# A change to a kernel

A Trainium2 kernel in raw Bass. Each change is traced through the code before it is run; then its result is given, and at the end why.

## The inputs

From the reference program:

~~~python
kernel_name = 'mk_gps_d1_gnn_r8_853ba5'
~~~

The reference program's inputs, by name, type and shape:

~~~text
x: float32 [12500, 256]
src: int32 [200000]
dst: int32 [200000]
L0_gnn_w1: float32 [256, 256]
L0_gnn_b1: float32 [256]
L0_gnn_gamma: float32 [256]
L0_gnn_beta: float32 [256]
L0_gnn_w2: float32 [256, 256]
L0_gnn_b2: float32 [256]
L0_gnn_w_gcn: float32 [256, 256]
L0_gnn_b_gcn: float32 [256]
L0_mix_wq: float32 [256, 256]
L0_mix_bq: float32 [256]
L0_mix_wk: float32 [256, 256]
L0_mix_bk: float32 [256]
L0_mix_wv: float32 [256, 256]
L0_mix_bv: float32 [256]
L0_mix_wo: float32 [256, 256]
L0_mix_bo: float32 [256]
L0_ffn_W_gat: float32 [256, 16]
L0_ffn_att_src: float32 [4, 4]
L0_ffn_att_dst: float32 [4, 4]
L0_ffn_b_gat: float32 [16]
L0_ffn_ln_gamma: float32 [16]
L0_ffn_ln_beta: float32 [16]
L0_ffn_W1: float32 [4, 256, 512]
L0_ffn_b1: float32 [4, 512]
L0_ffn_W2: float32 [4, 512, 256]
L0_ffn_b2: float32 [4, 256]
L0_ffn_edge_index: int32 [2, 131072]
~~~

## The kernel

This version passes the check below. Parts that the changes do not touch are left out, as marked.

~~~python
from contextlib import ExitStack, nullcontext
import concourse.bass as bass
from concourse import mybir
F32 = mybir.dt.float32
I32 = mybir.dt.int32
U32 = mybir.dt.uint32
U16 = mybir.dt.uint16
BF16 = mybir.dt.bfloat16
ALU = mybir.AluOpType
ACT = mybir.ActivationFunctionType
AX = mybir.AxisListType
N = 12500
D = 256
P = 128
TN = 125
NT = N // TN
SUB = 4
BN = SUB * TN
NB = N // BN
# ... lines 20 to 22 left out
E_GCN, GCN_P = 200000, 125
# ... lines 24 to 31 left out
UNIT_GCN = 1
S_GCN = steps_for(E_GCN, UNIT_GCN)
G_GCN = -(-S_GCN // P)
NE, FF = 4, 512
# ... lines 36 to 38 left out
GW = GH * NE
ROW = GW + GH
TROW = ROW + GH
SELF = 1 << 14
HALF = E_GAT // P
GC = -(-(E_GAT + N) // P)
# ... lines 45 to 50 stand in the diff
        body(i * 2 + 1, i, 1)
    if NB % 2:
        body(NB - 1, NB // 2, 0)
class Mem:
# ... lines 55 to 67 left out
    def sb(self, name, shape, dt=F32):
        return self.ctx.enter_context(self.nc.sbuf_tensor(name, shape, dt))
    def ps(self, name, shape, dt=F32):
        return self.ctx.enter_context(self.nc.psum_tensor(name, shape, dt))
    def sem(self, name):
        self.sems.append(self.nc.alloc_semaphore(name))
        return self.sems[-1]
    def gather_sem(self, name):
        self.kept.append(self.nc.alloc_semaphore(name))
        return self.kept[-1]
    def dram(self, name, shape, dt=F32):
        return self.nc.dram_tensor(name, shape, dt).ap()
def constants(nc, m, K):
    K.ident = m.sb("ident", [P, P])
    K.ones = m.sb("ones", [P, P])
    K.before = m.sb("before", [P, P])
    K.iota = m.sb("iota", [P, P])
    K.iota_h = m.sb("iota_h", [P, P], BF16)
    K.head = m.sb("head", [P, P])
    K.part = m.sb("part", [P, 1])
# ... lines 88 to 90 left out
    with nc.Block() as block:
        @block.gpsimd
        def _(pool):
            pool.memset(K.ident[:], 0.0).then_inc(q_s, 1)
            pool.memset(K.ones[:], 1.0).then_inc(q_s, 1)
            pool.memset(K.before[:], 0.0).then_inc(q_s, 1)
            pool.iota(iota_i[:], [[1, P]], base=0, channel_multiplier=0).then_inc(q_s, 1)
            pool.iota(part_i[:], [[1, 1]], base=0, channel_multiplier=1).then_inc(q_s, 1)
# ... lines 99 to 111 left out
        def _(dve):
            dve.wait_ge(q_s, 5)
            dve.tensor_copy(K.iota[:], iota_i[:]).then_inc(v_s, 1)
            dve.tensor_copy(K.iota_h[:], iota_i[:]).then_inc(v_s, 1)
# ... lines 116 to 122 left out
def places(nc, K, tag, n_part, cols, tile_h, cnt_all, base, place, unsorted=None):
    with ExitStack() as ctx:
# ... lines 125 to 137 left out
        with nc.Block() as block:
            @block.vector
            def _(dve):
                with where(dve, unsorted):
# ... lines 142 to 156 left out
                    def mark(t, e):
                        dve.tensor_scalar(eq[q, e], tile_h[q], K.iota[q, bass.ds(t, 1)], None,
                                          ALU.is_equal).then_inc(marked, 1)
# ... lines 160 to 198 left out
class Scatter:
    def __init__(self, m, tag, pairs, n_part, place, pay):
        self.pairs, self.q, self.place, self.pay = pairs, slice(0, n_part), place, pay
        self.at = m.sb(tag + "_at", [P, HALVES, BATCH], U32)
# ... lines 203 to 205 left out
    def run(self, pool, first, rounds):
        q = self.q
        def one(i, h):
            c = (i + first) * (BATCH * HALVES) + h * BATCH
            pool.tensor_copy(self.at[q, h], self.place[q, bass.ds(c, BATCH)]).then_inc(self.staged, 1)
# ... lines 211 to 233 left out
def load_edges(nc, m, K, A):
    K.unsorted = m.sb("unsorted", [1, 1], I32)
    K.gcn_pay = m.sb("gcn_pay", [P, GCN_C, 2], I32)
    K.gcn_tile = m.sb("gcn_tile", [P, GCN_C], BF16)
    K.gcn_node = m.sb("gcn_node", [P, GCN_C], BF16)
    with ExitStack() as ctx:
# ... lines 240 to 244 left out
        after = m.sb("after", [P, 1], I32)
# ... lines 246 to 252 left out
        with nc.Block() as block:
# ... lines 254 to 276 left out
            def _(dve):
# ... lines 278 to 286 left out
                done(dve.tensor_copy(K.gcn_tile[0:c], ti[0:c]))
                done(dve.scalar_tensor_tensor(K.gcn_node[0:c], ti[0:c], -float(TN), raw[0:c, 1], ALU.mult, ALU.add))
# ... lines 289 to 300 left out
def first_half(nc, K, A):
    HB = 16
    rounds = GCN_C // HB
    each = rounds // NB
    c = GCN_P
    with ExitStack() as ctx:
        m = Mem(nc, ctx)
        w1T = m.sb("w1T", [P, KC, D])
        w2 = m.sb("w2", [P, KC, D])
        wgT = m.sb("wgT", [P, KC, D])
# ... lines 311 to 319 stand in the diff
        st6 = m.sb("a_st6", [P, 2, SUB, 6])
# ... lines 321 to 328 stand in the diff
        pb = m.ps("a_pb", [P, 512])
        (w_s, both_s, numbered, node_s, tile_s, used, st_s, mv_s, eps_s, root_s, rec_s, xn_s, turned, xnT_s, h_s, hT_s,
         stat_s, deg_s, v) = (m.sem("a_" + s) for s in (
             "w", "both", "numbered", "node", "tile", "used", "st", "mv", "eps", "root", "rec", "xn", "turned", "xnT",
             "h", "hT", "stat", "deg", "v"))
        x_in = [m.sem(f"a_x_in{s}") for s in range(3)]
        stored = [m.sem(f"a_stored{s}") for s in range(2)]
        q = slice(0, TN)
        def hT(k):
            return K.acc[:].rearrange("p (k j) f -> p k (j f)", j=SUB)[:, k, 0:KC * BN].rearrange("p (c n) -> p c n", c=KC)
        with nc.Block() as block:
            @block.sync
            def _(sp):
# ... lines 342 to 348 left out
                with nc.allow_non_contiguous_dma(reason="biases"):
                    for t, a in ((b1c, A.b1), (b2c, A.b2)):
# ... lines 351 to 361 left out
            def _(pe):
                def degrees(r):
# ... lines 364 to 370 stand in the diff
                    pe.wait_ge(xn_s, (k + 1) * SUB)
                    if k:
                        pe.wait_ge(xnT_s, k * KC)
                    for ch in range(KC):
                        for j in range(SUB):
                            mm = pe.transpose(ptr[:, ch, j * TN:(j + 1) * TN], xn[q, k % 2, j, ch * P:(ch + 1) * P],
                                              K.ident[q, q])
# ... lines 378 to 400 left out
                mm.then_inc(both_s, 1)
                pe.wait_ge(numbered, 1 + KC)
# ... lines 403 to 409 stand in the diff
                def root(k):
                    act.wait_ge(eps_s, k + 1)
# ... lines 412 to 414 left out
                for k in range(NB):
# ... lines 416 to 421 left out
                        act.wait_ge(turned, k * KC + ch + 1)
                        act.copy(xnT[:, k % 2, ch], ptr[:, ch, 0:BN]).then_inc(xnT_s, 1)
# ... lines 424 to 440 stand in the diff
                    for j in range(SUB):
                        dve.bn_stats(st6[q, s, j], xin[q, k % 3, j]).then_inc(st_s, 1)
# ... lines 443 to 461 left out
                dve.tensor_copy(number, K.iota_h[:, 0:TN].unsqueeze(2).to_broadcast([P, TN, HB])).then_inc(numbered, 1)
# ... lines 463 to 478 left out
                dve.wait_ge(w_s, 16 * 5)
# ... lines 480 to 488 stand in the diff
                dve.wait_ge(both_s, 2)
# ... lines 490 to 496 stand in the diff
def table_rows(nc, K, A):
    with ExitStack() as ctx:
# ... lines 499 to 504 left out
        px = m.ps("r_px", [P, 2, SUB, D])
# ... lines 506 to 508 left out
        q = slice(0, TN)
        G = G_GCN
        wide = P * UNIT_GCN
# ... lines 512 to 525 left out
        cols = m.sb("t_cols", [P, 2, 2, P])
        ptr = m.ps("t_ptr", [P, 2, 4, P])
        t_s, split, turned, used, tile_s = (m.sem("t_" + s) for s in ("v", "split", "turned", "used", "tile"))
        fetched = m.gather_sem("t_fetched")
        TABLE = 16 + G
        at = [4 + g for g in range(G)]
        def hT(k):
            return K.acc[:].rearrange("p (k j) f -> p k (j f)", j=SUB)[:, k, 0:KC * BN].rearrange("p (c n) -> p c n", c=KC)
        with nc.Block() as block:
            @block.sync
            def _(sp):
# ... lines 537 to 539 left out
                for k in range(NB):
                    if k == 1:
                        sp.wait_ge(t_s, TABLE)
                        with nc.allow_non_contiguous_dma(reason="a small table"):
                            sp.dma_start(K.gcn_td.rearrange("(g p) -> p g", p=P), tile_i[:]).then_inc(tile_s, 16)
                    if k == 3:
                        sp.wait_ge(tile_s, 16)
                        sp.dma_start(K.gcn_tiles[:], K.gcn_td.rearrange("(a s) -> a s", a=1)).then_inc(tile_s, 16)
# ... lines 548 to 551 left out
                sp.wait_ge(tile_s, 32)
# ... lines 553 to 583 left out
            def _(act):
# ... lines 585 to 593 left out
                def rows(k):
# ... lines 595 to 604 left out
            def _(dve):
# ... lines 606 to 647 left out
                def split_up(g):
# ... lines 649 to 652 left out
                    dve.tensor_copy(cols[:, s, 0], pair[:, g, :, 0]).then_inc(split, 1)
                    dve.tensor_scalar(cols[:, s, 1], pair[:, g, :, 1], node0[:, g:g + 1], None, ALU.subtract).then_inc(split, 1)
# ... lines 655 to 658 left out
                for k in range(NB):
                    for a in range(2):
                        two = slice(2 * a, 2 * a + 2)
# ... lines 662 to 664 left out
                        dve.tensor_tensor(tmp[q, k % 2, two], px[q, k % 2, two],
                                          K.b_both[q].unsqueeze(1).to_broadcast([TN, 2, D]), ALU.add).then_inc(tmp_s, 1)
                    if k + 1 in at:
                        split_up(at.index(k + 1))
                    if k - 1 in at:
                        take(at.index(k - 1))
# ... lines 671 to 674 left out
SLOTS = S_GCN // 2
def gather_mix(nc, K, A):
    RING, HB = 4, 16
# ... lines 678 to 684 stand in the diff
        area = m.sb("m_area", [P, 9148])
        def part(at, size, shape=None, **kw):
            view = area[:, at:at + size]
            return view.rearrange(shape, **kw) if shape else view
# ... lines 689 to 708 left out
        tile_i = part(1024, 1024).bitcast(I32)
        tile_h = part(2048, 512).bitcast(BF16)
# ... lines 711 to 717 stand in the diff
        heads = m.sb("m_heads", [P, KC, P])
        rn = m.sb("m_rn", [P, 2, SUB, 8])
        cnt2, upto, ends, tot = (m.sb("m_" + s, [P, NT]) for s in ("cnt2", "upto", "ends", "tot"))
        pa = m.ps("m_pa", [P, 512])
        pb = m.ps("m_pb", [P, 512])
        pc = m.ps("m_pc", [P, 512])
# ... lines 724 to 727 left out
        (raw_s, id_s, node_s, tile_s, used, last_s, lastp) = (m.sem("d_" + s) for s in (
            "raw", "id", "node", "tile", "used", "last", "lastp"))
        in_n, out_q, in_q, in_x, out_x = ([m.sem(f"m_{x}{s}") for s in range(2)] for x in (
            "in_n", "out_q", "in_q", "in_x", "out_x"))
        half = GAT_C // HB
        X = [K.so_x[:, b] for b in range(2)]
        raw = X[1].bitcast(I32).rearrange("p (a c) -> p a c", a=2)
        loops = X[0][:, HALF:2 * HALF].bitcast(I32)
        own = K.so_own[:]
# ... lines 737 to 739 left out
        pt = m.ps("so_pt", [P, 4, P])
        loaded, made, v, turned, copied, listed, back, sign_s = (m.sem("so_" + x) for x in (
            "loaded", "made", "v", "turned", "copied", "listed", "back", "sign"))
        q = slice(0, TN)
# ... lines 744 to 752 left out
        K.goes, K.opens, K.cut = (flat[:, 4 * HALF - (i + 1) * GC:4 * HALF - i * GC] for i in range(3))
        K.gat_src = own[:, 0:GC].bitcast(U32)
        with nc.Block() as block:
            @block.gpsimd
            def _(pool):
                pool.iota(loops, [[-1, HALF]], base=E_GAT - 1, channel_multiplier=-HALF).then_inc(made, 1)
                pool.iota(odd[:], [[1, 1]], base=0, channel_multiplier=1).then_inc(made, 1)
                for g in range(S_GCN // 4):
                    if g >= RING:
                        pool.wait_ge(mm_s, 2 * (g - RING + 1))
                    for j in range(4):
                        pool.indirect_dma_start(out=rows[:, g % RING, j], out_offset=None, in_=K.table,
                                                in_offset=bass.IndirectOffsetOnAxis(
                                                    ap=K.gcn_srcT[:, 4 * g + j:4 * g + j + 1], axis=0)
                                                ).then_inc(got[g % RING], 16)
            @block.sync
            def _(sp):
# ... lines 770 to 773 left out
                sp.dma_start(bv, A.bv.rearrange("(a c o) -> a c o", a=1, c=KC).to_broadcast([P, KC, P])).then_inc(w_s, 16)
# ... lines 775 to 818 left out
            def _(pe):
                def gathered(p):
                    g, j = divmod(p, 2)
                    if j == 0:
                        pe.wait_ge(hot_s, g + 1)
                        pe.wait_ge(got[g % RING], 64 * (g // RING + 1))
# ... lines 825 to 831 stand in the diff
                    n = k * KC + o
                    if o == 0:
# ... lines 834 to 837 left out
                    for c in range(KC):
                        mm = pe.matmul(pa[:, 0:BN], wq[:, c, o * P:(o + 1) * P], xnT[:, k % 2, c], start=c == 0, stop=c == KC - 1)
# ... lines 840 to 858 left out
                def middle(i):
                    if i == 4:
                        pe.wait_ge(mid_s, 9)
                        for c in range(KC):
                            pe.transpose(pa[:, c * P:(c + 1) * P], kvm[:, c], K.ident[:])
# ... lines 864 to 872 left out
                def second(k, r):
# ... lines 874 to 884 left out
                    if r == 2:
                        pe.wait_ge(r_s, 2 * (k + 1))
                        for j in range(SUB):
                            mm = pe.transpose(pa[0:8, j * TN:(j + 1) * TN], rn[q, s, j], K.ident[q, q])
                        mm.then_inc(rT_s, 1)
                    if r in (3, 4):
                        c = r - 3
                        pe.wait_ge(rc_s, k + 1)
                        pe.matmul((pb, pa)[c][:, 0:BN], heads[0:8, c], rnT[0:8], start=True, stop=True).then_inc(b_s, 1)
# ... lines 894 to 903 left out
                def degrees(i):
                    r, b0 = divmod(4 * i, HB)
                    if b0 == 0:
# ... lines 907 to 913 stand in the diff
                def turner():
                    def turn(src, h):
                        if h[0]:
                            pe.wait_ge(copied, h[0])
                        for g in range(4):
                            mm = pe.transpose(pt[:, g], src[:, (h[1] * 4 + g) * P:(h[1] * 4 + g + 1) * P], K.ident[:])
# ... lines 920 to 955 left out
                order = turner()
                for p in range(SLOTS):
                    gathered(p)
                    k, r = divmod(p - MIX1, W1)
                    if 0 <= k < NB:
                        if r in (0, 2):
                            project_q(k, r // 2)
                        elif r in (3, 5, 7, 9):
                            project_kv(k, (r - 3) // 2)
                        elif r in (6, 8, 10, 12):
# ... lines 966 to 971 left out
                        degrees(p - HIST - W3)
# ... lines 973 to 978 stand in the diff
            def _(act):
                def q_parts(k, o):
# ... lines 981 to 985 left out
                    act.activation(qe[:, o], pa[:, 0:BN], ACT.Relu, bias=bq[:, 1, o:o + 1], scale=-1.0).then_inc(qe_s, 1)
                    if k >= 2:
                        act.wait_ge(out_q[k % 2], 16 * (k // 2))
                    act.activation(qf[:, k % 2, o], pa[:, 0:BN], ACT.Relu, bias=bq[:, 0, o:o + 1]).then_inc(qr_s, 1)
# ... lines 990 to 1002 left out
                def second(k):
# ... lines 1004 to 1006 left out
                    act.copy(rnT[0:8], pa[0:8, 0:BN]).then_inc(rc_s, 1)
# ... lines 1008 to 1053 left out
                order = copier()
                for p in range(SLOTS):
                    k, r = divmod(p - MIX1, W1)
                    if 0 <= k < NB:
                        if r in (0, 2):
                            q_parts(k, r // 2)
                        elif r in (3, 5, 7, 9):
# ... lines 1061 to 1064 left out
                    if p % 2 == 0:
                        next(order, None)
# ... lines 1067 to 1081 stand in the diff
                        if p or b:
                            dve.wait_ge(add_s, 2 * p + b)
                        dve.tensor_tensor(a, a, ps[q, p % 4, b], ALU.add).then_inc(add_s, 1)
# ... lines 1085 to 1092 left out
                def middle(i):
# ... lines 1094 to 1100 left out
                    if i == 2:
# ... lines 1102 to 1107 left out
                        dve.tensor_tensor(zc[:], mask[:], kvs[:, :, P:P + 1].to_broadcast([P, KC, 8]), ALU.mult).then_inc(mid_s, 1)
                    if i == 5:
                        dve.wait_ge(midp_s, 1)
                        dve.tensor_copy(kvT.rearrange("p c e -> p (c e)"), pa[:, 0:KC * P]).then_inc(mid_s, 1)
                        dve.tensor_copy(heads[0:8].rearrange("p c e -> p (c e)"), pb[0:8, 0:KC * P]).then_inc(mid_s, 1)
                    if i == 7:
                        dve.wait_ge(midp_s, 2)
                        dve.tensor_copy(kvw.rearrange("p c o -> p (c o)"), pa[:]).then_inc(mid_s, 1)
                def second(k, r):
# ... lines 1117 to 1125 left out
                    if r in (4, 5):
# ... lines 1127 to 1130 left out
                        dve.tensor_tensor(qs[:, c], qT[:, s, c], (pb, pa)[c][:, 0:BN], ALU.mult).then_inc(qs_s, 1)
# ... lines 1132 to 1137 left out
                        dve.tensor_tensor(two, two, (pb, pc)[a][q].rearrange("p (j f) -> p j f", j=2), ALU.add).then_inc(x_s, 1)
                def degrees(i):
# ... lines 1140 to 1151 stand in the diff
                        dve.tensor_scalar(tile_i, raw_d, 1.0 / TN, 0.5 / TN - 0.5, ALU.mult, ALU.add).then_inc(id_s, 1)
                        dve.wait_ge(id_s, 1)
                    if i == 1:
                        dve.tensor_copy(tile_h, tile_i).then_inc(id_s, 1)
                        dve.scalar_tensor_tensor(node_h, tile_i, -float(TN), raw_d, ALU.mult, ALU.add).then_inc(id_s, 1)
                    if i == 2:
                        dve.tensor_copy(number[:], K.iota_h[:, q].unsqueeze(2).to_broadcast([P, TN, HB])).then_inc(id_s, 1)
# ... lines 1159 to 1242 left out
                def lists():
# ... lines 1244 to 1271 left out
                    then(dve.tensor_scalar(K.opens, K.goes, -1.0, 1.0, ALU.mult, ALU.add))
                    yield
# ... lines 1274 to 1288 stand in the diff
                            q_sum(k, r // 2)
                        elif r in (4, 6, 8, 10):
# ... lines 1291 to 1298 left out
                    if p % 2 == 0:
                        next(order, None)
# ... lines 1301 to 1316 stand in the diff
                dve.wait_ge(last_s, 7)
                dve.wait_ge(one_s, 4)
                dve.tensor_tensor(K.gat_last[q], upto[q], ends[q], ALU.add).then_inc(last_s, 1)
def second_norm(nc, K, A):
    with ExitStack() as ctx:
# ... lines 1322 to 1334 left out
        ptr = m.ps("c_ptr", [P, 2, KC, 512])
        ph = m.ps("c_ph", [P, 2, 512])
        S = {n: m.sem("c_" + n) for n in (
            "w", "x1", "st", "mv", "eps", "root", "rec", "xf", "turned", "xfT", "h", "h_sb", "prod", "row", "trow", "out", "pass")}
# ... lines 1339 to 1341 left out
        with nc.Block() as block:
            @block.sync
            def _(sp):
                sp.dma_start(wg[:], A.W_gat.rearrange("(c p) o -> p c o", p=P)).then_inc(S["w"], 16)
                for n, a in enumerate((A.att_src, A.att_dst)):
                    sp.dma_start(att[:, n], a.rearrange("(o h) e -> o (h e)", o=1).to_broadcast([P, GW])
# ... lines 1348 to 1378 left out
            def _(dve):
# ... lines 1380 to 1417 left out
                shape = [TN, NT, GW]
# ... lines 1419 to 1467 left out
        self.b2 = m.sb("f_b2", [P, NE, D])
# ... lines 1469 to 1480 left out
def gat_experts(nc, K, A):
    W = 102
    chunks = GC // W
    at_block = [3, 5, 8, 10, 12, 15, 17, 19]
    with ExitStack() as ctx:
        m = Mem(nc, ctx)
        X = K.expert
        rows = m.sb("n_rows", [P, 3, W, TROW])
# ... lines 1489 to 1501 left out
        py = m.ps("p_py", [P, 2, 2, 512])
        head_s, v, exp_s, max_s, eaten, zeroed = (m.sem("n_" + s) for s in ("head", "v", "exp", "max", "eaten", "zeroed"))
        w_s, up_s, hh_s, down_s, xb_s, ob_s = (m.sem("p_" + s) for s in ("w", "up", "hh", "down", "xb", "ob"))
# ... lines 1505 to 1511 left out
        with nc.Block() as block:
# ... lines 1513 to 1526 left out
            def _(sp):
# ... lines 1528 to 1540 left out
                for e in range(NE):
                    sp.dma_start(X.w1[:, e], A.W1[e].rearrange("(c p) o -> p c o", p=P)).then_inc(w_s, 16)
                    sp.dma_start(X.w2[:, e], A.W2[e].rearrange("(c p) o -> p c o", p=P)).then_inc(w_s, 16)
                    sp.dma_start(X.b2[:, e], A.b2f[e:e + 1].to_broadcast([P, D])).then_inc(w_s, 16)
# ... lines 1545 to 1559 left out
                for s in range(2):
                    sp.wait_ge(stored[s], 16 * ((chunks + 1 - s) // 2))
                    sp.wait_ge(kept[s], 32 * ((EARLY + 1 - s) // 2))
                sp.wait_ge(zeroed, 17)
            @block.tensor
            def _(pe):
# ... lines 1566 to 1572 left out
                def down(k, e):
# ... lines 1574 to 1576 left out
                    for j in range(SUB):
                        X.down(pe, py, e, j).then_inc(down_s, 1)
# ... lines 1579 to 1586 left out
            def _(dve):
# ... lines 1588 to 1635 left out
                def take(k, e):
# ... lines 1637 to 1646 left out
                    for a in range(2):
                        pair = slice(2 * a, 2 * a + 2)
                        dve.wait_ge(down_s, (k * NE + e) * SUB + 2 * a + 2)
# ... lines 1650 to 1670 left out
            def _(act):
                def gelu(k, e):
                    if k or e >= 2:
                        act.wait_ge(down_s, (k * NE + e - 1) * SUB)
                    for o in range(MC):
                        act.wait_ge(up_s, k * (NE * MC) + e * MC + o + 1)
                        act.activation(X.hh[:, e % 2, o], ph[:, o, 0:BN], ACT.Gelu, bias=X.b1[:, e, o:o + 1]).then_inc(hh_s, 1)
# ... lines 1678 to 1692 left out
def gat_finish(nc, K):
    with ExitStack() as ctx:
# ... lines 1695 to 1704 left out
        part = m.sb("f_part", [P, 2, ROW])
# ... lines 1706 to 1710 left out
        with nc.Block() as block:
# ... lines 1712 to 1726 left out
            def _(pe):
# ... lines 1728 to 1732 left out
                pe.transpose(pb[:, 1], mx[r, 0:P], K.ident[r, r]).then_inc(turned, 1)
# ... lines 1734 to 1740 left out
            def _(dve):
# ... lines 1742 to 1766 left out
                for a, t in enumerate((carry[:, 0], row[:, 0:ROW])):
                    step(dve.tensor_tensor(part[:, a, 0:GW].rearrange("p (h e) -> p h e", h=GH),
                                           t[:, 0:GW].rearrange("p (h e) -> p h e", h=GH),
                                           two[:, a].unsqueeze(2).to_broadcast([P, GH, NE]), ALU.mult), wait=False)
                    step(dve.tensor_tensor(part[:, a, GW:ROW], t[:, GW:ROW], two[:, a], ALU.mult), wait=a == 1)
# ... lines 1772 to 1782 stand in the diff
        X = K.expert
        row = m.sb("e_row", [P, 3, GW])
# ... lines 1785 to 1791 left out
        ob = m.sb("z_ob", [P, RING, SUB, NE, D])
        part = m.sb("z_part", [P, RING, SUB, D])
        y = m.sb("z_y", [P, 2, SUB, D])
        ph = m.ps("z_ph", [P, MC, 512])
        py = m.ps("z_py", [P, 2, 2, 512])
        row_s, v, root, ex = (m.sem("e_" + s) for s in ("row", "v", "root", "exp"))
        gated, up_s, hh_s, down_s, y_s, part_s, sum_s = (m.sem("z_" + s) for s in (
            "gated", "up", "hh", "down", "y", "part", "sum"))
        in_o = [m.sem(f"z_in_o{s}") for s in range(RING)]
        out_o = [m.sem(f"z_out_o{s}") for s in range(RING)]
        in_x = [m.sem(f"z_in_x{s}") for s in range(2)]
        in_y = [m.sem(f"z_in_y{s}") for s in range(2)]
        out_y = [m.sem(f"z_out_y{s}") for s in range(2)]
        q = slice(0, TN)
        NY, NO = NE * SUB * 2, (NE - 1) * SUB
        with nc.Block() as block:
            @block.sync
            def _(sp):
                def out_rows(k):
                    return A.out[k * BN:(k + 1) * BN].rearrange("(j p) f -> p j f", p=TN)
                def load_late(i):
                    s = i % 2
                    if i >= 2:
                        sp.wait_ge(up_s, (i - 1) * NE * MC)
                    sp.dma_start(X.xfT[:, s], K.xfT_d[late[i]]).then_inc(in_x[s], 16)
                    if i >= 2:
                        sp.wait_ge(out_y[s], 32 * (i // 2))
                    rows_in_two(sp, y[:, s], K.x1_d[late[i]], in_y[s])
                def load_early(i):
                    s = i % RING
                    if i >= RING:
                        sp.wait_ge(sum_s, (i - RING + 1) * NO)
                    rows_in_two(sp, ob[:, s], K.o_d[ready[i]], in_o[s])
                def store_late(i):
                    sp.wait_ge(y_s, (i + 1) * NY)
                    rows_in_two(sp, out_rows(late[i]), y[:, i % 2], out_y[i % 2])
                def store_early(i):
                    sp.wait_ge(sum_s, (i + 1) * NO)
# ... lines 1830 to 1850 stand in the diff
                    sp.wait_ge(out_o[s], 32 * ((len(ready) + RING - 1 - s) // RING))
            @block.tensor
            def _(pe):
# ... lines 1854 to 1859 left out
                def down(i, e):
                    n = i * NE + e
                    pe.wait_ge(hh_s, (n + 1) * MC)
                    if n >= 2:
                        pe.wait_ge(y_s, (n - 1) * 2 * SUB)
                    for j in range(SUB):
                        X.down(pe, py, e, j).then_inc(down_s, 1)
                for i in range(len(late)):
# ... lines 1868 to 1874 left out
            def _(act):
                def gelu(i, e):
                    n = i * NE + e
                    if n >= 2:
                        act.wait_ge(down_s, (n - 1) * SUB)
                    for o in range(MC):
                        act.wait_ge(up_s, n * MC + o + 1)
                        act.activation(X.hh[:, e % 2, o], ph[:, o, 0:BN], ACT.Gelu, bias=X.b1[:, e, o:o + 1]).then_inc(hh_s, 1)
                def first_part(i):
                    s = i % RING
                    act.wait_ge(in_o[s], 32 * (i // RING + 1))
                    if i >= RING:
                        act.wait_ge(out_o[s], 32 * (i // RING))
                    for j in range(SUB):
                        t = ready[i] * SUB + j
                        act.activation(part[q, s, j], ob[q, s, j, 0], ACT.Copy, scale=K.gate[q, t, 0:1]).then_inc(part_s, 1)
                act.wait_ge(v, 10)
# ... lines 1892 to 1907 stand in the diff
                def step(ins):
                    n[0] += 1
                    ins.then_inc(v, 1)
                    dve.wait_ge(v, n[0])
                def wide(ap, width=GW):
                    return ap.unsqueeze(2).to_broadcast([TN, NT, width])
                def param(r):
                    return row[q, r].unsqueeze(1).to_broadcast([TN, NT, GW])
# ... lines 1916 to 1918 left out
                step(dve.tensor_tensor(agg[q].rearrange("p t (h e) -> p t h e", h=GH),
                                       K.gsum[q, :, 0:GW].rearrange("p t (h e) -> p t h e", h=GH),
                                       den[q].unsqueeze(3).to_broadcast([TN, NT, GH, NE]), ALU.mult))
# ... lines 1922 to 1924 left out
                step(dve.tensor_tensor(agg[q], agg[q], wide(st[q, 0]), ALU.subtract))
# ... lines 1926 to 1930 left out
                step(dve.tensor_tensor(agg[q], agg[q], wide(st[q, 1]), ALU.mult))
# ... lines 1932 to 1947 left out
                step(dve.tensor_tensor(sc[q], sc[q], wide(st[q, 2], NE), ALU.subtract))
                dve.sem_inc(root, 1)
                dve.wait_ge(ex, 1)
                step(dve.tensor_tensor(sc[q], sc[q], rank[q], ALU.mult))
                step(dve.tensor_reduce(st[q, 3], sc[q], AX.X, ALU.add))
# ... lines 1953 to 1975 stand in the diff
                    for e in range(1, NE):
                        for j in range(SUB):
                            g = K.gate[q, ready[i] * SUB + j, e:e + 1]
                            if e > 1:
# ... lines 1980 to 1990 stand in the diff
        class K:
            pass
        K.gcn_pairs = m.dram("gcn_pairs", [E_GCN + P, 2], I32)
        K.xnT_d = m.dram("xnT_d", [NB, P, KC, BN])
        K.qT_d = m.dram("qT_d", [NB, P, KC, BN])
        K.xfT_d = m.dram("xfT_d", [NB, P, KC, BN])
        K.pre_d = m.dram("pre_d", [NB, TN, SUB, D])
        K.x1_d = m.dram("x1_d", [NB, TN, SUB, D])
        K.table = m.dram("table", [N, D])
        K.gtab = m.dram("gtab", [N, TROW])
        K.gout = m.dram("gout", [LIST + P, TROW])
        K.o_d = m.dram("o_d", [EARLY, TN, SUB, NE, D])
        K.list_d = m.dram("list_d", [2 * E_GAT])
        K.gcn_td = m.dram("gcn_td", [G_GCN * P], I32)
        constants(nc, m, K)
        K.dinv = m.sb("dinv", [P, NT])
        K.gat_last = m.sb("gat_last", [P, NT], U32)
        K.gat_head = m.sb("gat_head", [P, 2], U32)
        K.whole = m.sb("gat_whole", [P, 1])
        K.so_x = m.sb("so_x", [P, 2, 2 * HALF])
        K.so_own = m.sb("so_own", [P, GC])
        with ExitStack() as c1:
# ... lines 2013 to 2015 left out
            K.gcn_tiles = m1.sb("gcn_tiles", [1, G_GCN * P], I32)
# ... lines 2017 to 2025 left out
                    K.degree = m6.sb("degree", [P, NT])
# ... lines 2027 to 2036 left out
        K.gsum = m.sb("gsum", [P, NT, TROW])
        K.expert = Expert(m)
# ... lines 2039 to 2043 left out
        K.gate = m.sb("gate", [P, NT, NE])
# ... lines 2045 to 2073 left out
~~~

## The check

Each version is built for the chip and then run in the instruction-level simulator with its race detector on. The run must end, and the outputs must be finite and agree with the reference within bounds. A version can fail by a data race, a semaphore race, a deadlock, NaN or inf, wrong values, a read of memory that it has not written, or a refusal by the build. The simulator fills memory that was never written with NaN and refuses most reads of bytes that still belong to an earlier tile. The race detector takes semaphore waits and drains, with what follows from them, as order. Queue order serves between TensorE's matmuls and transposes, except in the row-tile case below; on another engine it does not order a compute instruction's write after an earlier compute instruction's read, whatever the distance. It also counts as data races, when nothing orders them, two engines on one PSUM bank and 32-partition quadrant, reads included; two matmuls from different row tiles of one tiling mode into one bank and quadrant; and two Pool instructions in which different Q7 cores both read or both write the same 16 partitions, the cores being counted from each operand's start partition. A wait on an engine's compute instruction covers its earlier compute instructions. Most reads of SBUF or PSUM bytes last written under another tensor's name are refused, padding included.

## Change 1, to the kernel above

~~~diff
--- before.py
+++ after.py
@@ -45,6 +45,7 @@
 LIST = P * GC
 LOW, TOP = 10, 17
 EARLY = 21
+HEAD = 2
 def blocks(eng, body):
     with eng.Fori(0, NB // 2) as i:
         body(i * 2, i, 0)
@@ -311,9 +312,9 @@
         b1c = m.sb("b1c", [P, KC])
         b2c = m.sb("b2c", [P, KC])
         b2r = m.sb("b2r", [P, KC, P])
-        on, ot, number = (t[:, 0:n * HB // 2].bitcast(BF16).rearrange("p (s n b) -> p s n b", s=k, b=HB) for t, n, k in (
-            (K.so_x[:, 0], 2 * TN, 2), (K.so_x[:, 1], 2 * NT, 2), (K.so_own, TN, 1)))
-        number = number[:, 0]
+        on = K.so_x[:, 0, 0:TN * HB].bitcast(BF16).rearrange("p (s n b) -> p s n b", s=2, b=HB)
+        ot = K.so_x[:, 1, 0:NT * HB].bitcast(BF16).rearrange("p (s b n) -> p s b n", s=2, b=HB)
+        number = K.so_own[:, 0:TN * HB // 2].bitcast(BF16).rearrange("p (n b) -> p n b", b=HB)
         xin = m.sb("a_xin", [P, 3, SUB, D])
         xn = m.sb("a_xn", [P, 2, SUB, D])
         xnT = m.sb("a_xnT", [P, 2, KC, BN])
@@ -321,8 +322,9 @@
         mv = m.sb("a_mv", [P, 2, SUB, 2])
         rs = m.sb("a_rs", [P, 2, SUB, 2])
         stats = m.sb("a_stats", [P, KC, NB, 6])
+        by_tile = m.sb("a_by_tile", [P, TN])
         deg = m.sb("a_deg", [P, NT])
-        pdeg = m.ps("a_pdeg", [P, NT])
+        pdeg = m.ps("a_pdeg", [P, 2, P])
         ptr = m.ps("a_ptr", [P, KC, 512])
         ph = m.ps("a_ph", [P, KC, 512])
         pw = m.ps("a_pw", [P, 512])
@@ -364,7 +366,7 @@
                     pe.wait_ge(node_s, r + 1)
                     pe.wait_ge(tile_s, r + 1)
                     for b in range(HB):
-                        mm = pe.matmul(pdeg[q], on[0:c, r % 2, :, b], ot[0:c, r % 2, :, b], start=r == 0 and b == 0,
+                        mm = pe.matmul(pdeg[0:NT, 0, q], ot[0:c, r % 2, b], on[0:c, r % 2, :, b], start=r == 0 and b == 0,
                                        stop=r == rounds - 1 and b == HB - 1)
                     mm.then_inc(used, 1)
                 def turn(k):
@@ -403,7 +405,9 @@
                 for a in range(KC):
                     mm = pe.matmul(pb[:, 0:D], b2r[:, a], wgT[:, a], start=a == 0, stop=a == KC - 1)
                 mm.then_inc(both_s, 1)
-                pe.wait_ge(deg_s, 2)
+                pe.wait_ge(deg_s, 1)
+                pe.transpose(pdeg[q, 1, 0:NT], by_tile[0:NT], K.ident[0:NT, 0:NT]).then_inc(both_s, 1)
+                pe.wait_ge(deg_s, 3)
                 pe.matmul(pb[:, D:D + NT], K.ones[q], K.degree[q], start=True, stop=True).then_inc(both_s, 1)
             @block.scalar
             def _(act):
@@ -424,17 +428,19 @@
                     for o in range(KC):
                         act.wait_ge(h_s, k * KC + o + 1)
                         act.activation(hT(k)[:, o], ph[:, o, 0:BN], ACT.Identity, bias=b1c[:, o:o + 1]).then_inc(hT_s, 1)
-                act.wait_ge(deg_s, 1)
+                act.wait_ge(deg_s, 2)
                 act.activation(deg[q], deg[q], ACT.Sqrt).then_inc(root_s, 1)
             @block.vector
             def _(dve):
                 def onehot(r):
                     if r >= 2:
                         dve.wait_ge(used, r - 1)
-                    for out, ids, width, sem in ((on, K.gcn_node, TN, node_s), (ot, K.gcn_tile, NT, tile_s)):
-                        dve.tensor_tensor(out[0:c, r % 2], number[0:c, 0:width],
-                                          ids[0:c, r * HB:(r + 1) * HB].unsqueeze(1).to_broadcast([c, width, HB]),
-                                          ALU.is_equal).then_inc(sem, 1)
+                    cols = slice(r * HB, (r + 1) * HB)
+                    dve.tensor_tensor(on[0:c, r % 2], number[0:c], K.gcn_node[0:c, cols].unsqueeze(1).to_broadcast([c, TN, HB]),
+                                      ALU.is_equal).then_inc(node_s, 1)
+                    wide = [c, HB, NT]
+                    dve.tensor_tensor(ot[0:c, r % 2], K.iota_h[0:c, 0:NT].unsqueeze(1).to_broadcast(wide),
+                                      K.gcn_tile[0:c, cols].unsqueeze(2).to_broadcast(wide), ALU.is_equal).then_inc(tile_s, 1)
                 def statistics(k):
                     s = k % 2
                     dve.wait_ge(x_in[k % 3], 32 * (k // 3 + 1))
@@ -480,9 +486,11 @@
                 for a in range(KC):
                     dve.tensor_scalar(b2r[:, a], K.ones[:], b2c[:, a:a + 1], None, ALU.mult).then_inc(numbered, 1)
                 dve.wait_ge(used, rounds)
-                dve.tensor_scalar(deg[q], pdeg[q], 1.0, None, ALU.add).then_inc(deg_s, 1)
-                dve.tensor_copy(K.degree[q], pdeg[q]).then_inc(deg_s, 1)
+                dve.tensor_copy(by_tile[0:NT], pdeg[0:NT, 0, q]).then_inc(deg_s, 1)
                 of_h(NB - 1)
+                dve.wait_ge(both_s, 3)
+                dve.tensor_scalar(deg[q], pdeg[q, 1, 0:NT], 1.0, None, ALU.add).then_inc(deg_s, 1)
+                dve.tensor_copy(K.degree[q], pdeg[q, 1, 0:NT]).then_inc(deg_s, 1)
                 dve.wait_ge(stat_s, NB * KC)
                 for o in range(KC):
                     dve.bn_aggr(K.hmv[:, o], stats[:, o].rearrange("p n s -> p (n s)")).then_inc(v, 1)
@@ -490,7 +498,7 @@
                 dve.tensor_copy(K.both[:].rearrange("p c f -> p (c f)"), pw[:]).then_inc(v, 1)
                 dve.wait_ge(root_s, NB + 1)
                 dve.reciprocal(K.dinv[q], deg[q]).then_inc(v, 1)
-                dve.wait_ge(both_s, 3)
+                dve.wait_ge(both_s, 4)
                 dve.tensor_copy(K.b_both[:], pb[:, 0:D]).then_inc(v, 1)
                 dve.tensor_copy(K.cnt[:], pb[:, D:D + NT]).then_inc(v, 1)
                 dve.wait_ge(v, KC + 4)
@@ -678,7 +686,7 @@
     with ExitStack() as ctx:
         m = Mem(nc, ctx)
         rows = m.sb("g_rows", [P, RING, 4, D])
-        hot = m.sb("g_hot", [P, 3, 4, TN])
+        hot = m.sb("g_hot", [P, 4, 4, TN])
         ps = m.ps("g_ps", [P, 4, 2, D])
         hot_s, mm_s, add_s = (m.sem("g_" + s) for s in ("hot", "mm", "add"))
         got = [m.gather_sem(f"g_got{h}") for h in range(RING)]
@@ -711,7 +719,8 @@
         node_h = part(2560, 512).bitcast(BF16)
         number = part(3072, 1000).bitcast(BF16).rearrange("p (n b) -> p n b", b=HB)
         on = part(4072, 2000).bitcast(BF16).rearrange("p (s n b) -> p s n b", s=2, b=HB)
-        ot = part(6072, 1600).bitcast(BF16).rearrange("p (s n b) -> p s n b", s=2, b=HB)
+        ot = part(6072, 1600).bitcast(BF16).rearrange("p (s b n) -> p s b n", s=2, b=HB)
+        by_tile = part(7672, TN)
         bq = m.sb("m_bq", [P, 2, KC])
         mask = m.sb("m_mask", [P, KC, 8])
         zc = m.sb("m_zc", [P, KC, 8])
@@ -825,7 +834,7 @@
                     if p >= 4:
                         pe.wait_ge(add_s, 2 * p - 6)
                     for b in range(2):
-                        mm = pe.matmul(ps[q, p % 4, b], hot[:, g % 3, 2 * j + b], rows[:, g % RING, 2 * j + b],
+                        mm = pe.matmul(ps[q, p % 4, b], hot[:, g % 4, 2 * j + b], rows[:, g % RING, 2 * j + b],
                                        start=True, stop=True, skip_group_check=True)
                     mm.then_inc(mm_s, 1)
                 def project_q(k, o):
@@ -907,7 +916,7 @@
                         pe.wait_ge(node_s, r + 1)
                         pe.wait_ge(tile_s, r + 1)
                     for b in range(b0, b0 + 4):
-                        mm = pe.matmul(pa[q, 0:NT], on[:, r % 2, :, b], ot[:, r % 2, :, b], start=r == 0 and b == 0,
+                        mm = pe.matmul(pa[0:NT, q], ot[:, r % 2, b], on[:, r % 2, :, b], start=r == 0 and b == 0,
                                        stop=r == half - 1 and b == HB - 1)
                     if b0 + 4 == HB:
                         mm.then_inc(used, 1)
@@ -973,6 +982,8 @@
                     if p % 2 == 0:
                         next(order, None)
                 pe.wait_ge(last_s, 1)
+                pe.transpose(pa[q, 0:NT], by_tile[0:NT], K.ident[0:NT, 0:NT]).then_inc(lastp, 1)
+                pe.wait_ge(last_s, 2)
                 pe.matmul(pb[:, 0:NT], K.ones[q], cnt2[q], start=True, stop=True).then_inc(lastp, 1)
                 pe.matmul(pc[q, 0:NT], K.before[q, q], cnt2[q], start=True, stop=True).then_inc(lastp, 1)
             @block.scalar
@@ -1067,15 +1078,18 @@
             @block.vector
             def _(dve):
                 def build(g):
-                    if g >= 3:
-                        dve.wait_ge(mm_s, 2 * (g - 2))
+                    if g >= 4:
+                        dve.wait_ge(mm_s, 2 * (g - 3))
                     shape = [P, 4, TN]
-                    dve.tensor_tensor(hot[:, g % 3], K.iota[:, q].unsqueeze(1).to_broadcast(shape),
+                    dve.tensor_tensor(hot[:, g % 4], K.iota[:, q].unsqueeze(1).to_broadcast(shape),
                                       K.gcn_dstT[:, 4 * g:4 * g + 4].unsqueeze(2).to_broadcast(shape), ALU.is_equal
                                       ).then_inc(hot_s, 1)
-                def add(p):
-                    tiles = [dve.value_load(K.gcn_tiles[0:1, 2 * p + b:2 * p + b + 1], min_val=0, max_val=NT - 1)
-                             for b in range(2)]
+                def tiles_of(g):
+                    _, four = nc.values_load_multi_w_load_instructions(
+                        K.gcn_tiles[0:1, 4 * g:4 * g + 4], [mybir.EngineType.DVE], min_val=0, max_val=NT - 1,
+                        skip_runtime_bounds_check_because="written above as min(count, NT - 1), and a count is not negative")
+                    return four
+                def add(p, tiles):
                     dve.wait_ge(mm_s, p + 1)
                     for b in range(2):
                         a = K.acc[q, bass.ds(tiles[b], 1), :].rearrange("p a f -> p (a f)")
@@ -1140,12 +1154,16 @@
                     r, at = divmod(i, W3)
                     if at > 1:
                         return
-                    out, ids, width, sem = ((on, node_h, TN, node_s), (ot, tile_h, NT, tile_s))[at]
+                    cols = slice(r * HB, (r + 1) * HB)
                     if r >= 2:
                         dve.wait_ge(used, r - 1)
-                    dve.tensor_tensor(out[:, r % 2], number[:, 0:width],
-                                      ids[:, r * HB:(r + 1) * HB].unsqueeze(1).to_broadcast([P, width, HB]),
-                                      ALU.is_equal).then_inc(sem, 1)
+                    if at == 0:
+                        dve.tensor_tensor(on[:, r % 2], number, node_h[:, cols].unsqueeze(1).to_broadcast([P, TN, HB]),
+                                          ALU.is_equal).then_inc(node_s, 1)
+                    else:
+                        wide = [P, HB, NT]
+                        dve.tensor_tensor(ot[:, r % 2], K.iota_h[:, 0:NT].unsqueeze(1).to_broadcast(wide),
+                                          tile_h[:, cols].unsqueeze(2).to_broadcast(wide), ALU.is_equal).then_inc(tile_s, 1)
                 def numbers(i):
                     if i == 0:
                         dve.wait_ge(raw_s, 16)
@@ -1274,15 +1292,18 @@
                     then(dve.tensor_scalar(K.cut, K.goes, -1.0, BIG, ALU.add, ALU.mult))
                 order, after = sorter(), lists()
                 build(0)
+                build(1)
                 dve.memset(ve[:, :, :, P:P + 1], 1.0).then_inc(one_s, 1)
                 dve.wait_ge(w_s, 16 * 9)
                 dve.tensor_scalar(bq[:, 1], bq[:, 0], -1.0, None, ALU.mult).then_inc(one_s, 1)
                 dve.tensor_tensor(b_out[0:1, 0], b_out[0:1, 0], b_out[0:1, 1], ALU.add).then_inc(one_s, 1)
                 dve.memset(K.gat_last[:], 0).then_inc(one_s, 1)
                 for p in range(SLOTS):
-                    if p % 2 == 0 and p // 2 + 1 < S_GCN // 4:
-                        build(p // 2 + 1)
-                    add(p)
+                    if p % 2 == 0:
+                        tiles = tiles_of(p // 2)
+                        if p // 2 + 2 < S_GCN // 4:
+                            build(p // 2 + 2)
+                    add(p, tiles[p % 2 * 2:p % 2 * 2 + 2])
                     k, r = divmod(p - MIX1, W1)
                     if 0 <= k < NB:
                         if r in (1, 3):
@@ -1301,16 +1322,18 @@
                     if p >= HIST - 40 and p % 2 == 1:
                         next(after, None)
                 dve.wait_ge(used, half)
+                dve.tensor_copy(by_tile[0:NT], pa[0:NT, q]).then_inc(last_s, 1)
+                dve.wait_ge(lastp, 1)
                 dve.tensor_copy(cnt2[q], pa[q, 0:NT]).then_inc(last_s, 1)
-                dve.wait_ge(lastp, 2)
-                dve.wait_ge(last_s, 1)
+                dve.wait_ge(lastp, 3)
+                dve.wait_ge(last_s, 2)
                 dve.tensor_copy(tot[:], pb[:, 0:NT]).then_inc(last_s, 1)
                 dve.tensor_tensor(upto[q], cnt2[q], pc[q, 0:NT], ALU.add).then_inc(last_s, 1)
-                dve.wait_ge(last_s, 3)
+                dve.wait_ge(last_s, 4)
                 dve.tensor_tensor_scan(ends[:], tot[:], tot[:], 0.0, ALU.add, ALU.bypass).then_inc(last_s, 1)
-                dve.wait_ge(last_s, 4)
+                dve.wait_ge(last_s, 5)
                 dve.tensor_tensor(ends[:], ends[:], tot[:], ALU.subtract).then_inc(last_s, 1)
-                dve.wait_ge(last_s, 5)
+                dve.wait_ge(last_s, 6)
                 dve.tensor_tensor(upto[q], upto[q], ends[q], ALU.add).then_inc(last_s, 1)
                 dve.wait_ge(last_s, 6)
                 dve.tensor_scalar(ends[:], K.iota[:, 0:NT], float(TN), K.part[:], ALU.mult, ALU.add).then_inc(last_s, 1)
@@ -1772,11 +1795,13 @@
                 step(dve.tensor_tensor(new[:, 0:ROW], part[:, 0], part[:, 1], ALU.add))
                 assert n[0] == 19
 def finale(nc, K, A):
-    late = list(range(EARLY, NB))
-    order = []
-    for i, k in enumerate(late):
-        order += [k] + list(range(EARLY * i // len(late), EARLY * (i + 1) // len(late)))
-    ready = [k for k in order if k < EARLY]
+    late, ready = list(range(EARLY, NB)), list(range(EARLY))
+    parts = len(late) * NE
+    ahead = [HEAD + (EARLY - HEAD) * (n + 1) // parts for n in range(parts)]
+    order = [("ready", i) for i in range(HEAD if parts else EARLY)]
+    for n in range(parts):
+        order.append(("late", n))
+        order += [("ready", i) for i in range(ahead[n - 1] if n else HEAD, ahead[n])]
     RING = 3
     with ExitStack() as ctx:
         m = Mem(nc, ctx)
@@ -1830,21 +1855,21 @@
                     rows_in_two(sp, out_rows(ready[i]), part[:, i % RING], out_o[i % RING])
                 for n, a in enumerate((A.b_gat, A.ln_gamma, A.ln_beta)):
                     sp.dma_start(row[:, n], a.rearrange("(a o) -> a o", a=1).to_broadcast([P, GW])).then_inc(row_s, 16)
-                load_late(0)
+                if late:
+                    load_late(0)
                 for i in range(RING):
                     load_early(i)
-                load_late(1)
-                for k in order:
-                    if k in late:
-                        i = late.index(k)
-                        store_late(i)
-                        if i + 2 < len(late):
-                            load_late(i + 2)
-                    else:
-                        i = ready.index(k)
+                if late:
+                    load_late(1)
+                for kind, i in order:
+                    if kind == "ready":
                         store_early(i)
                         if i + RING < len(ready):
                             load_early(i + RING)
+                    elif i % NE == NE - 1:
+                        store_late(i // NE)
+                        if i // NE + 2 < len(late):
+                            load_late(i // NE + 2)
                 for s in range(2):
                     sp.wait_ge(out_y[s], 32 * ((len(late) + 1 - s) // 2))
                 for s in range(RING):
@@ -1892,16 +1917,14 @@
                 act.activation(st[q, 1], st[q, 1], ACT.Sqrt).then_inc(root, 1)
                 act.wait_ge(root, 2)
                 act.activation(sc[q], sc[q], ACT.Exp).then_inc(ex, 1)
-                gelu(0, 0)
-                gelu(0, 1)
+                for n in range(min(2, parts)):
+                    gelu(0, n)
                 act.wait_ge(gated, 1)
-                for k in order:
-                    if k in late:
-                        i = late.index(k)
-                        for e in range(2 if i == 0 else 0, NE):
-                            gelu(i, e)
-                    else:
-                        first_part(ready.index(k))
+                for kind, i in order:
+                    if kind == "ready":
+                        first_part(i)
+                    elif 2 <= i + 1 < parts:
+                        gelu((i + 1) // NE, (i + 1) % NE)
             @block.vector
             def _(dve):
                 n = [0]
@@ -1953,23 +1976,23 @@
                 step(dve.reciprocal(st[q, 3], st[q, 3]))
                 step(dve.tensor_tensor(K.gate[q], sc[q], wide(st[q, 3], NE), ALU.mult))
                 dve.sem_inc(gated, 1)
-                def weigh_late(i):
+                def weigh_late(i, e):
                     s = i % 2
-                    dve.wait_ge(in_y[s], 32 * (i // 2 + 1))
-                    for e in range(NE):
-                        n0 = i * NY + e * (2 * SUB)
-                        for j in range(SUB):
-                            g = K.gate[q, late[i] * SUB + j, e:e + 1]
-                            if n0:
-                                dve.wait_ge(y_s, n0 - SUB + j + 1)
-                            dve.scalar_tensor_tensor(y[q, s, j], X.b2[q, e], g, y[q, s, j], ALU.mult, ALU.add).then_inc(y_s, 1)
-                        for j in range(SUB):
-                            g = K.gate[q, late[i] * SUB + j, e:e + 1]
-                            if j % 2 == 0:
-                                dve.wait_ge(down_s, (i * NE + e) * SUB + j + 2)
-                            dve.wait_ge(y_s, n0 + j + 1)
-                            dve.scalar_tensor_tensor(y[q, s, j], py[q, e % 2, j // 2, (j % 2) * D:(j % 2 + 1) * D], g,
-                                                     y[q, s, j], ALU.mult, ALU.add).then_inc(y_s, 1)
+                    if e == 0:
+                        dve.wait_ge(in_y[s], 32 * (i // 2 + 1))
+                    n0 = i * NY + e * (2 * SUB)
+                    for j in range(SUB):
+                        g = K.gate[q, late[i] * SUB + j, e:e + 1]
+                        if n0:
+                            dve.wait_ge(y_s, n0 - SUB + j + 1)
+                        dve.scalar_tensor_tensor(y[q, s, j], X.b2[q, e], g, y[q, s, j], ALU.mult, ALU.add).then_inc(y_s, 1)
+                    for j in range(SUB):
+                        g = K.gate[q, late[i] * SUB + j, e:e + 1]
+                        if j % 2 == 0:
+                            dve.wait_ge(down_s, (i * NE + e) * SUB + j + 2)
+                        dve.wait_ge(y_s, n0 + j + 1)
+                        dve.scalar_tensor_tensor(y[q, s, j], py[q, e % 2, j // 2, (j % 2) * D:(j % 2 + 1) * D], g,
+                                                 y[q, s, j], ALU.mult, ALU.add).then_inc(y_s, 1)
                 def weigh_early(i):
                     s = i % RING
                     dve.wait_ge(part_s, (i + 1) * SUB)
@@ -1980,11 +2003,11 @@
                                 dve.wait_ge(sum_s, i * NO + (e - 2) * SUB + j + 1)
                             dve.scalar_tensor_tensor(part[q, s, j], ob[q, s, j, e], g, part[q, s, j], ALU.mult, ALU.add
                                                      ).then_inc(sum_s, 1)
-                for k in order:
-                    if k in late:
-                        weigh_late(late.index(k))
+                for kind, i in order:
+                    if kind == "ready":
+                        weigh_early(i)
                     else:
-                        weigh_early(ready.index(k))
+                        weigh_late(i // NE, i % NE)
 def program(nc, A):
     with ExitStack() as ctx:
         m = Mem(nc, ctx)
~~~

### Trace

1. Hunks in order.
 - `HEAD = 2` is added.
 - `first_half`: the views `on`, `ot`, `number`; the new SBUF tensor `a_by_tile`; `pdeg` becomes `[P, 2, P]`.
 - `degrees`: the matmul operands swap and the output becomes `pdeg[0:NT, 0, q]`.
 - PE tail: waits `deg_s` 1, transposes into `pdeg[q, 1, 0:NT]` with `both_s`, waits `deg_s` 3.
 - Act waits `deg_s` 2. `onehot` is rewritten. DVE tail: `by_tile` copy, `both_s` 3, later `both_s` 4.
 - `gather_mix`: `hot` has 4 slots; `ot` is re-laid out; `by_tile` sits at area 7672; `g % 4`; output `pa[0:NT, q]`; PE tail transpose with `lastp`; `build`, `tiles_of`, `add`; `degrees`; loop prologue; the final `last_s` chain.
 - `finale`: a new `order` of ("ready", i) and ("late", n), used by sp, act and dve.

2. Views in `first_half`. `on` takes 125·16 = 2000 fp32 = 4000 bf16 = 2·125·16. `ot` takes 1600 fp32 = 3200 bf16 = 2·16·100. `number` takes 1000 fp32 = 2000 bf16 = 125·16. All match. In `onehot`, `ot` compares `K.iota_h[0:c, 0:NT]`, written in `constants`, with `K.gcn_tile` broadcast over NT. The shape [c, 16, 100] matches `ot[0:c, r % 2]`, so `ot[.., b, t]` is 1 where edge b has tile t.

3. Matmul `pdeg[0:NT, 0, q]`: stationary `ot[0:c, r % 2, b]` is [125, 100] and moving `on[0:c, r % 2, :, b]` is [125, 125], giving [100, 125] counts by tile and node. `pdeg` is 256 fp32 = 1024 bytes, inside one 2 KiB bank. PSUM: 1 + 2 (`ptr`) + 2 (`ph`) + 1 + 1 = 7 banks, within 8.

4. Does the transpose into the same bank disturb the count? DVE copies `by_tile` after `used` reaches `rounds` and raises `deg_s` to 1; PE waits for 1. The accumulation is over and its reader finished, and `by_tile[0:NT]` is fully written before PE reads it. The output goes to columns 128 to 227. The Trainium skill says that `first_mm` clears bits and not data, and nothing accumulates afterwards in any case. Closed.

5. Counts: `both_s` is 2 after the `pb` product, 3 after the transpose, 4 after the ones product. DVE waits 3, then writes `deg` (`deg_s` 2) and `K.degree` (3); PE waits 3 and Act waits 2. `of_h(NB - 1)` now stands between the copy and the wait. Could that cycle? Act's `hT` for block NB-1 comes before its `deg_s` wait, and PE's tail transpose needs only `deg_s` 1, which precedes `of_h`. The earlier `both_s` product needs `numbered` 1 + KC, raised before the copy. No cycle among the printed lines.

6. `hot` with four slots. `build(g)` for g ≥ 4 waits `mm_s` 2(g-3), which is every matmul of group g-4, the old occupant. Builds 0 and 1 precede the loop; at p = 4, `build(4)` waits `mm_s` 2, and `add(3)` has already waited for 4. At any even p, `build(p/2+2)` waits `mm_s` p-2, already met. PE's `hot_s` wait g + 1 is met by building in order. No deadlock. The growth is 2000 bytes per partition; the full total cannot be formed from the printed lines.

7. `tiles_of(g)` loads columns 4g to 4g+3; p = 2g uses entries 0 and 1 and p = 2g+1 uses 2 and 3, which equal the old 2p + b. The table was waited for in `table_rows` (`tile_s`, 32). The behaviour of the multi-load helper in the builder is not printed; the call alone shows no fault.

8. `gather_mix` histogram: `ot` [P, 16, 100] per slot, output `pa[0:NT, q]`, [100, 125]. `by_tile` occupies area 7672 to 7797 of 9148, directly after `ot` (6072 + 1600 = 7672). Some other `part` ranges are left out, so a clash there cannot be judged.

9. PE tail: waits `last_s` 1 (`by_tile` copied out of `pa`), transposes to `pa[q, 0:NT]` (`lastp` 1), waits `last_s` 2 (`cnt2` read from `pa`), then two matmuls give `lastp` 2 and 3. DVE waits 1, then 3. These agree.

10. Now the rest of the `last_s` chain, counted by hand.
 - `by_tile` copy: 1. `cnt2`: 2. `tot`: 3. `upto` = cnt2 + pc: 4.
 - Wait 4, scan into `ends`: 5. Wait 5, `ends` minus `tot`: 6.
 - Wait 6, `tensor_tensor(upto[q], upto[q], ends[q], ALU.add)`: 7.
 - Then the unchanged context line `dve.wait_ge(last_s, 6)`, followed by `tensor_scalar(ends[:], K.iota[:, 0:NT], ...)`: 8.
 - Then the unchanged `dve.wait_ge(last_s, 7)` and `tensor_tensor(K.gat_last[q], upto[q], ends[q], ALU.add)`: 9.

11. Is the second wait for 6 enough? In the old count `upto += ends` was increment 6, so it covered that read. Now that instruction is increment 7, and the wait for 6 is already met by the subtract. The `tensor_scalar` overwrites `ends` while nothing orders it after the `upto` add that reads `ends[q]`. Both are DVE, and on that engine queue order does not order a write after an earlier read.

12. Is the wait for 7 enough? It is met by the `upto` add, while the `tensor_scalar` that writes `ends` is increment 8. So `K.gat_last` reads `ends` directly after its writer with no wait on it. The Trainium skill says the DVE drain does not make a same-engine read-after-write safe without a semaphore. `one_s` 4 rests on earlier memsets and adds no order. This is an unordered write and read of `ends`, on every schedule. It is not a semaphore race: only DVE's printed instructions raise `last_s` here, in order.

13. `finale`: late = 21..24, parts = 16, `ahead[n]` = 2 + 19(n+1)//16, so `ahead[0]` = 3 and `ahead[15]` = 21; all 21 ready blocks appear once. Act does gelu 0 and 1 first, then at late n gelu n+1 from n = 1; gelu 2 needs `down_s` 4, which PE reaches from gelu 0. `weigh_late(0, 0)` needs `down_s` 2 and 4. At n = 3, sp's `store_late(0)` waits `y_s` 32, produced by parts 0 to 3. Ready block 3 on Act waits `out_o[0]` 32 from `store_early(0)`, which sp issued earlier. No cycle is seen.

14. Weighing: the certain fault is in the `last_s` tail, where two waits were left one short after an increment was added. The first met is the write of `ends` against the `upto` add's read, then the read of `ends` for `K.gat_last`. Nothing printed fails earlier; the space total, the load helper and the left-out `part` ranges are the remaining unknowns. The forecast is a data race on `ends`.

Verdict before the run: it fails with a data race (chance of passing: 4 in 100).

### Result

The version failed with a data race.

~~~text
RaceCondition: Single-core race (core 0)
WRITE(m_ends) without proper synchronization with prior op READ(m_ends) which is DVE instruction #3673, but this WRITE is only synchronized with DVE instructions through #3672.
Prior Instruction I-39026 : DVE TensorTensor wait:S[d_last]>=6 out=[dt.float32@m_upto_set:[[100, 125], [1, 100]]] in=[dt.float32@m_upto_set:[[100, 125], [1, 100]], dt.float32@m_ends_set:[[100, 125], [1, 100]]] op=AluOpType.add  update:S[d_last]++1
Current Instruction I-39028 : DVE TensorScalarPtr wait:S[d_last]>=6 out=[dt.float32@m_ends_set:[[100, 128], [1, 100]]] in=[dt.float32@iota_set:[[128, 128], [1, 100]], 125, dt.float32@part_set:[[1, 128], [1, 1]]] op0=AluOpType.mult reverse0=False op1=AluOpType.add reverse1=False apply_transpose=False is_tensor_scalar_addr=False is_scalar_tensor_tensor=False is_tensor_tensor_scan=False negate_second_output=False  update:S[d_last]++1
~~~

## Trying a fix

Steps 10 to 12 found this fault: DVE read #3673 is I-39026, the add into `upto`, increment 7 of `d_last`, while I-39028 writes `m_ends` after a wait for 6. Both that wait and the `K.gat_last` wait for 7 must rise by one.

~~~diff
--- before.py
+++ after.py
@@ -1336,7 +1336,7 @@
                 dve.wait_ge(last_s, 6)
                 dve.tensor_tensor(upto[q], upto[q], ends[q], ALU.add).then_inc(last_s, 1)
-                dve.wait_ge(last_s, 6)
+                dve.wait_ge(last_s, 7)
                 dve.tensor_scalar(ends[:], K.iota[:, 0:NT], float(TN), K.part[:], ALU.mult, ALU.add).then_inc(last_s, 1)
-                dve.wait_ge(last_s, 7)
+                dve.wait_ge(last_s, 8)
                 dve.wait_ge(one_s, 4)
                 dve.tensor_tensor(K.gat_last[q], upto[q], ends[q], ALU.add).then_inc(last_s, 1)
~~~

The wait for 7 covers the `upto` add before `ends` is overwritten, and the wait for 8 covers that overwrite before `K.gat_last` reads it. Both counts are raised earlier on DVE, so neither wait can hang. No space is added. The remaining risk is a second fault in the reordered `finale`, which the first failure would have hidden; its printed waits and its order on the engines agree, so a pass is likely. Chance of passing: 90 in 100.

The patched version passed the check.

The run confirms that the two raised waits clear the race and that nothing it hid, `finale` included, fails this check; the patched version was not run on a chip. The patch cures the fault and gives up no part of the change. Each wait names the increment just before it, so neither adds more order than needed. The two waits were run together, not each alone. The printed chain shows no other stale target.

## Why change 1 failed

The deciding rule comes from the check: off TensorE, queue order does not order a compute instruction's write after an earlier compute instruction's read. Before the change, increment 6 was the `upto` add itself, so the wait for 6 protected the write of `ends`, and the wait for 7 covered that write before `K.gat_last` read it.

On a chip, whether the write after the read does harm is left open here. For the second pair, the Trainium skill's Vector engine page reports measured stale reads in some cases where the next instruction reads what the previous one wrote without a semaphore, so harm is possible there (not run).

The trace in hindsight. Steps 10 to 12 decided it, and their counts and their conclusion hold. One detail of step 12 is inexact: of the four DVE instructions that raise `one_s`, two are memsets and the others are a `tensor_scalar` and a `tensor_tensor`. All four stand before the loop, so the wait still adds no order here. Step 12's second fault, the read of `ends` for `K.gat_last`, was in the failing version though the message does not name it; the patched version waits for 8 there. Because the patched version passes with only these two waits changed, the doubts left open in step 6 (space), step 7 (the multi-load helper) and step 8 (the unseen `part` ranges) are settled for this check. Those doubts rested on left-out lines or builder behaviour.

To carry over. When an instruction that increments a semaphore is inserted into a counted chain, recount every wait on that semaphore whose target was meant for an increment after the insertion, on whichever engine the wait stands, including waits that the diff shows only as unchanged context.
